# A change to a kernel

A Trainium2 kernel in raw Bass. Each change is traced through the code before it is run; then its result is given, and at the end why.

## The inputs

From the reference program:

~~~python
kernel_name = 'mk_seq_postln_d1_jaxref_r8_0e5d3e'
~~~

The reference program's inputs, by name, type and shape:

~~~text
L0_attn_x: float32 [4, 512, 128]
L0_attn_wq: float32 [128, 128]
L0_attn_wk: float32 [128, 128]
L0_attn_wv: float32 [128, 128]
L0_attn_wgq: float32 [128, 64]
L0_attn_wgk: float32 [128, 64]
L0_attn_wgv: float32 [128, 64]
L0_attn_r_out_w: float32 [64, 128]
L0_attn_gate_local_w: float32 [16, 8]
L0_attn_gate_remote_w: float32 [16, 8]
L0_attn_w_out: float32 [128, 128]
L0_ffn_W1: float32 [8, 128, 512]
L0_ffn_b1: float32 [8, 512]
L0_ffn_W2: float32 [8, 512, 128]
L0_ffn_b2: float32 [8, 128]
~~~

## The kernel

This version passes the check below. Parts that the changes do not touch are left out, as marked.

~~~python
from contextlib import ExitStack
import concourse.bass as bass
from concourse import mybir
ALU = mybir.AluOpType
ACT = mybir.ActivationFunctionType
AX = mybir.AxisListType
F32 = mybir.dt.float32
BF16 = mybir.dt.bfloat16
I32 = mybir.dt.int32
U32 = mybir.dt.uint32
P = 128
NEG = -1.0e30
ROUND = 12582912.0
def bass_windowed_latent_attention_hash_moe(
    nc, x, wq, wk, wv, wgq, wgk, wgv, r_out_w, gate_l, gate_r, w_out, W1, b1, W2, b2, out, seg,
):
    NB, S, D = x.shape
    H, HD = gate_l.shape
    LD = wgq.shape[1]
    LH = LD // HD
    W = 32
    NL = 64
    CH = S // NL
    LB = P // CH
    GO = 2 * P
    VG = W * 2 + 2 * 16
    E, _, F = W1.shape
    FC = F // P
    KT_ = S // P
    T = NB * KT_
    BLK = P // W
    HP = H // 2
    LP = LH // 2
    PW = 2 * HD + 2
    SCALE = float(HD) ** -0.5
    EPS = 1e-5
    SEG = seg.shape[0] // E
    XW = D + 1
    EARLY = T - KT_
    FULL = (EARLY * P - E * (P - 1) + P - 1) // P
    HEAD = FULL - 1
    WR = 3
    TS = 40
    GT = P // TS
    TT = -(-E // GT)
    LAST = (T * P + E * (P - TS - 1)) // P
    NT2 = LAST - FULL
    ENTRIES = NT2 + 1
    SLOTS = LAST + 1
    ORDER = [1, 2, 3, 0, 4, 5, 6, 7]
    with ExitStack() as ctx:
        def sb(name, shape, dt=F32):
            return ctx.enter_context(nc.sbuf_tensor(name, shape, dt))
        def bank(name, dt=F32):
            return ctx.enter_context(nc.psum_tensor(name, [P, 512], dt))
        def sem(name):
            return ctx.enter_context(nc.semaphore(name))
        x_tok = sb("x_tok", [P, T, D])
# ... lines 59 to 75 left out
        KT = sb("KT", [P, 2, S])
        QT = sb("QT", [P, 2, S])
# ... lines 78 to 80 left out
        GQT = sb("GQT", [P, 2, S])
# ... lines 82 to 107 left out
        before = sb("before", [P, P], BF16)
# ... lines 109 to 123 left out
        Z = E
# ... lines 125 to 140 left out
        table = sb("table", [1, ENTRIES, 4], I32)
        bound_table = sb("bound_table", [1, 2], I32)
        w1_s = sb("w1_s", [P, E + 1, F])
        w2_s = sb("w2_s", [P, E + 1, FC, D])
# ... lines 145 to 152 left out
        w1f = sb("w1f", [P, WR, 2, F])
        w1a, w1b, w2a, w2b = (sb(n, [P, F]) for n in ("w1a", "w1b", "w2a", "w2b"))
        xs = sb("xs", [P, D])
        xsT = sb("xsT", [P, P])
        ha = sb("ha", [P, FC, P])
        hb = sb("hb", [P, FC, P])
        hc = sb("hc", [P, FC, P])
        xb = sb("xb", [P, D])
# ... lines 161 to 167 left out
        xt = sb("xt", [P, TT, XW])
        xTt = sb("xTt", [P, E, TS])
        ysT = sb("ysT", [P, E, TS])
        y2t = sb("y2t", [P, TT, D])
        st2t = sb("st2t", [P, TT, 6])
        mv2t = sb("mv2t", [P, TT, 2])
        rstd2t = sb("rstd2t", [P, TT])
        yot = sb("yot", [P, TT, D])
        bS = [ctx.enter_context(nc.psum_tensor(f"bS{j}", [P, 1024], F32)) for j in range(2)]
        own = [bS[j][:].rearrange("p (z c) -> p z c", c=256)[:, 0:4:3, :] for j in range(2)]
        bT = bank("bT")
        bV = bank("bV")
        bJ = bank("bJ")
        bL = bank("bL")
        rT, rM, aT, wO = (bL[:, i * P:(i + 1) * P] for i in range(4))
        bA, bB, bX, bY = bS[0][:, 0:512], bS[0][:, 512:1024], bS[1][:, 0:512], bV
        slot_sum = [bS[1][:, 512:1024], bV, bT]
        slot_turn = [bJ, bT, bS[1][:, 512:1024]]
        slot_back = [bJ, bL, bJ]
        slot_hidden = [(ha, bA), (hb, bB), (hc, bX)]
        x_in = [sem(f"x_in{b}") for b in range(NB)]
        wk_in, wq_in, wgq_in, wg_in, wv_in, wo_in, g_in = (
            sem(n) for n in ("wk_in", "wq_in", "wgq_in", "wg_in", "wv_in", "wo_in", "g_in"))
        gmat_ok = sem("gmat_ok")
        ident_ok = sem("ident_ok")
        spare_ok = sem("spare_ok")
        heads_ok = sem("heads_ok")
        masks_ok = sem("masks_ok")
        vconst_ok = sem("vconst_ok")
        pj_ready = sem("pj_ready")
        pj_free = sem("pj_free")
# ... lines 199 to 232 left out
        full_ok = sem("full_ok")
# ... lines 234 to 238 left out
        first_in = sem("first_in")
        half_down = sem("half_down")
        w2a_ok = sem("w2a_ok")
        w2b_ok = sem("w2b_ok")
        xb_ok = sem("xb_ok")
        w1a_ok = sem("w1a_ok")
        w1b_ok = sem("w1b_ok")
        tail_in = [sem(f"tail_in{t}") for t in range(TT)]
        tail_up = sem("tail_up")
        tail_out = sem("tail_out")
# ... lines 249 to 263 left out
        table_ok = sem("table_ok")
# ... lines 265 to 274 left out
        up_b = sem("up_b")
        relu = sem("relu")
        relu_b = sem("relu_b")
        down = sem("down")
# ... lines 279 to 290 left out
        def behind_latent(t):
            b, k = divmod(t, KT_)
            return {0: [("xT", b + 1)], 1: [("Q", b + 1)]}.get(k, []) if b + 1 < NB else []
        def behind_remote(t):
            b, k = divmod(t, KT_)
            u = [("G", b + 1)] if k == 2 and b + 1 < NB else []
            if k == 1 and 2 <= b < NB:
                u.append(("R", b - 2))
            return u
        def behind_weighing(t):
            b, k = divmod(t, KT_)
            u = {0: [("K", b + 1)], 1: [("GQ", b + 1)]}.get(k, []) if b + 1 < NB else []
            if t == 2:
                u.append(("B", 0))
            return u
        def others(t):
            return behind_latent(t) + behind_remote(t) + behind_weighing(t)
# ... lines 308 to 310 left out
        for use in (first_uses + early_uses + [("V", 0)] + others(0)
                    + [u for t in range(1, T + 3) for u in [("R", NB - 2)] * (t == T - 1) + [("V", t)] * (t < T) + others(t)]):
            pj[use] = len(pj)
        early_bank = {("WT", 0): bS[0][:, 0:512], ("WG", 0): bS[0][:, 512:1024], ("K", 0): bT, ("Q", 0): bS[1][:, 0:512], ("GQ", 0): bV, ("G", 0): bL}
        block = ctx.enter_context(nc.Block())
        def load_table(eng, tab, entries, ready, most, least=0):
            eng.wait_ge(ready, 1)
            return [eng.value_load(tab[0:1, i:i + 1], min_val=least, max_val=most) for i in entries]
        rows1, experts1 = table1[:, 0, :], table1[:, 1, :]
        def load_bound(eng):
            return load_table(eng, bound_table, [0], table_ok, LAST, FULL + 1)[0]
        def entry_of(k):
            return nc.s_assert_within(k - FULL, 0, NT2 - 1,
                                      skip_runtime_bounds_check_because="the loop ends at the table's last entry")
        def first_expert(eng, name):
            kept_expert = eng.alloc_register(name)
            eng.reg_mov(kept_expert, load_table(eng, table[:, 0, :], [1], table_ok, E - 1)[0])
            return kept_expert
        def load_next(eng, k):
            at = entry_of(k)
            return eng.value_load(table[0:1, bass.ds(at, 1), 2:3].rearrange("a n c -> a (n c)"),
                                  min_val=0, max_val=E - 1)
        def groups_of(t):
            return range(t * GT, min((t + 1) * GT, E))
        def expand(eng, dst, src, mask, n):
            return eng.tensor_tensor(
                dst, src.unsqueeze(1).to_broadcast([src.shape[0], n, src.shape[1]]),
                mask.unsqueeze(2).to_broadcast([src.shape[0], n, src.shape[1]]), ALU.mult)
        @block.sync
        def _(sp):
            xr = x.rearrange("b (k p) d -> b p k d", p=P)
            def load_x(b):
                sp.dma_start(x_tok[:, b * KT_:(b + 1) * KT_, :], xr[b]).then_inc(x_in[b], 16)
# ... lines 344 to 356 left out
            for t in range(T):
# ... lines 358 to 363 left out
                if t >= T - E - 4:
                    e = t - (T - E - 4)
                    if e <= E:
                        sp.dma_start(w1_s[:, e, :], W1[e % E]).then_inc(f_in, 16)
                        sp.dma_start(w2_s[:, e, :, :], W2[e % E].rearrange("(c p) d -> p c d", p=P)).then_inc(f_in, 16)
            def load_full_weights(j):
                if j >= WR:
                    sp.wait_ge(up_b, j - WR + 1)
                for s in range(2):
                    sp.dma_start(w1f[:, j % WR, s, :].unsqueeze(1),
                                 W1[bass.ds((experts[j] + s) % E, 1)].rearrange("e p f -> p e f")).then_inc(w1f_in[j % WR], 16)
            rows, experts = [], []
            for j in range(FULL):
                rows += load_table(sp, rows1, [j], full_ok, E * SEG - P)
                if j == 0:
                    experts += load_table(sp, experts1, [j], full_ok, E - 1)
                    load_full_weights(j)
                    sp.wait_ge(scattered, 16 * EARLY)
                sp.dma_start(xrow[:, j * XW:(j + 1) * XW], seg[bass.ds(rows[j], P), :]).then_inc(full_in[j], 16)
                if 1 <= j + 1 < WR:
                    experts += load_table(sp, experts1, [j + 1], full_ok, E - 1)
                    load_full_weights(j + 1)
            for j in range(WR, FULL):
                experts += load_table(sp, experts1, [j], full_ok, E - 1)
                load_full_weights(j)
            sp.sem_inc(tile_in, 16 * FULL)
            sp.sem_inc(kept, 16 * FULL)
            def load_tile(k, row):
                sp.wait_ge(kept, k * 16)
                sp.wait_ge(xT_up, k)
                sp.dma_start(xs[:], seg[bass.ds(row, P), 0:D]).then_inc(tile_in, 16)
                sp.dma_start(xrow[:, bass.ds(k * XW, XW)], seg[bass.ds(row, P), :]).then_inc(kept, 16)
            tail = load_table(sp, tail_table, range(E), tails_ok, E * SEG - TS)
            last = load_bound(sp)
            e = load_table(sp, table[:, 0, :], [1], table_ok, E - 1)[0]
            for s, w1_to, w2_to in ((0, w1a, w2a), (1, w1b, w2b)):
                a = (e + s) % E
                sp.dma_start(w1_to[:].unsqueeze(1),
                             W1[bass.ds(a, 1)].rearrange("e p f -> p e f")).then_inc(first_in, 16)
                sp.dma_start(w2_to[:].rearrange("p (c d) -> p c d", c=FC),
                             W2[bass.ds(a, 1)].rearrange("e (c p) d -> p (e c) d", p=P)).then_inc(first_in, 16)
            sp.wait_ge(scattered_late, 16 * KT_)
            for g in range(E):
                h = (g % GT) * TS
                sp.dma_start(xt[h:h + TS, g // GT, :], seg[bass.ds(tail[g], TS), :]).then_inc(tail_in[g // GT], 16)
            with sp.Fori(FULL, last) as k:
                at = entry_of(k)
                load_tile(k, sp.value_load(table[0:1, bass.ds(at, 1), 0:1].rearrange("a n c -> a (n c)"),
                                           min_val=0, max_val=E * SEG - P))
            sp.wait_ge(xT_up, last)
            sp.dma_start(xs[:], seg[(E - 1) * SEG:(E - 1) * SEG + P, 0:D]).then_inc(tile_in, 16)
        @block.gpsimd
        def _(pool):
            count = [0]
            def link(ins):
                count[0] += 1
                ins.then_inc(pool_step, 1)
                pool.wait_ge(pool_step, count[0])
            def keep(v, base, pattern, mult, fill=0.0):
                link(nc.gpsimd.affine_select(out=v, in_=v, compare_op=ALU.is_ge, fill=fill, base=base,
                                             pattern=pattern, channel_multiplier=mult))
            link(nc.gpsimd.memset(ident[:], 0.0))
            nc.gpsimd.affine_select(out=ident[:], in_=ident[:], compare_op=ALU.not_equal, fill=1.0, base=0,
                                    pattern=[[-1, P]], channel_multiplier=1).then_inc(ident_ok, 1)
# ... lines 428 to 444 left out
            def latent_constants():
                link(nc.gpsimd.memset(headmask[:], 1.0 / CH))
                keep(headmask[:], 0, [[-LB, LH], [0, HD]], 1)
                keep(headmask[:], LB - 1, [[LB, LH], [0, HD]], -1)
            def negated_identity():
                link(nc.gpsimd.memset(minus[:], 0.0))
                nc.gpsimd.affine_select(out=minus[:], in_=minus[:], compare_op=ALU.not_equal, fill=-1.0, base=0,
                                        pattern=[[-1, P]], channel_multiplier=1).then_inc(minus_ok, 1)
            def latent_counts():
                link(nc.gpsimd.tensor_scalar(
                    GVx[:, :, :, :, 2 * HD:].rearrange("p q m a c -> p (q m) a c"),
                    headmask[:].rearrange("p (a c d) -> p a c d", c=2, d=HD)[:, :, :, 0].unsqueeze(1).to_broadcast(
                        [P, 2 * KT_, LP, 2]), float(CH), None, ALU.mult))
# ... lines 458 to 477 left out
            def slot_shares():
                link(nc.gpsimd.memset(share[:], 0.0))
                for i, first in enumerate((0, 1, 1 - E)):
                    ins = nc.gpsimd.affine_select(out=share[:], in_=share[:], compare_op=ALU.not_equal, fill=1.0,
                                                  base=first, pattern=[[1, E], [0, TS]], channel_multiplier=-1)
                    if i < 2:
                        link(ins)
                    else:
                        ins.then_inc(share_ok, 1)
            def gate_columns():
                pool.wait_ge(g_in, 32)
                for q in range(2):
                    nc.gpsimd.tensor_scalar(gmat[:, q * H:(q + 1) * H], blk16[:], gcol[:, q:q + 1], None,
                                            ALU.mult).then_inc(gmat_ok, 1)
            def expand_k(t):
                b, k = divmod(t, KT_)
                if k == 0:
                    pool.wait_ge(pj_free, pj[("K", b)] + 1)
                expand(nc.gpsimd, Kx[:, b % 2, :, W + k * P:W + (k + 1) * P], KT[:, b % 2, k * P:(k + 1) * P],
                       slot4[:], 4).then_inc(kx_done, 1)
# ... lines 498 to 513 left out
            def layernorm(t):
                q = t % 2
                pool.wait_ge(stats, t + 1)
                link(nc.gpsimd.tensor_scalar(rstd[:, q, :], mv[:, q, 1:2], EPS, None, ALU.add))
                ins = nc.gpsimd.tensor_tensor(rstd[:, q, :], rstd[:, q, :], half[:, 0:1], ALU.pow)
                if t == T - 1:
                    ins.then_inc(rstd_ok, 1)
                    return
                link(ins)
                nc.gpsimd.tensor_scalar(x1[:, t, 0:D], y[:, q, :], mv[:, q, 0:1], rstd[:, q, :],
                                        ALU.subtract, ALU.mult).then_inc(ln_done, 1)
            def scatter(c, rows, done):
                pool.wait_ge(placed, c + 1)
                if c == 0:
                    pool.wait_ge(padded, 16)
                for t in rows:
                    pool.wait_ge(ln_done, t + 1)
                    nc.gpsimd.indirect_dma_start(seg, bass.IndirectOffsetOnAxis(ap=pos[:, t:t + 1], axis=0),
                                                 x1[:, t, :], None).then_inc(done, 16)
            latent_constants()
            gate_columns()
# ... lines 535 to 564 left out
            def deviation(k):
                s = min(k, FULL - 1) if isinstance(k, int) else FULL - 1
                pool.wait_ge(bn2, k + 1)
                nc.gpsimd.tensor_tensor(rstd2[:, s:s + 1], mv2[:, s, 1:2], half[:, 1:2], ALU.add).then_inc(rs_eps, 1)
                pool.wait_ge(rs_eps, k + 1)
                nc.gpsimd.tensor_tensor(rstd2[:, s:s + 1], rstd2[:, s:s + 1], half[:, 0:1], ALU.pow).then_inc(rs_ok, 1)
            def store(k, at):
                pool.wait_ge(out_in, k * 16)
                nc.gpsimd.tensor_copy(idx[:], at.bitcast(U32)).then_inc(idx_ok, 1)
                pool.wait_ge(table_ok, 1)
                pool.wait_ge(idx_ok, k + 1)
                pool.wait_ge(yo_ok, k + 1)
                nc.gpsimd.indirect_dma_start(
                    rows_out, bass.IndirectOffsetOnAxis(ap=idx[:], axis=0), yo[:, FULL - 1, :], None,
                    bounds_check=T * P - 1, oob_is_err=False).then_inc(out_in, 16)
# ... lines 580 to 597 left out
            def tail_deviation(t):
                pool.wait_ge(tail_bn2, t + 1)
                n = len(groups_of(t)) * TS
                nc.gpsimd.tensor_tensor(rstd2t[0:n, t:t + 1], mv2t[0:n, t, 1:2], half[0:n, 1:2], ALU.add).then_inc(tail_eps, 1)
                pool.wait_ge(tail_eps, t + 1)
                nc.gpsimd.tensor_tensor(rstd2t[0:n, t:t + 1], rstd2t[0:n, t:t + 1], half[0:n, 0:1],
                                        ALU.pow).then_inc(tail_rs, 1)
            def tail_store(t):
                n = len(groups_of(t)) * TS
                pool.wait_ge(tail_in[t], 16 * len(groups_of(t)))
                pool.wait_ge(tail_yo, t + 1)
                nc.gpsimd.indirect_dma_start(
                    rows_out, bass.IndirectOffsetOnAxis(ap=xt[0:n, t, D:XW].bitcast(U32), axis=0), yot[0:n, t, :], None,
                    bounds_check=T * P - 1, oob_is_err=False).then_inc(tail_stored, 16)
# ... lines 612 to 617 left out
            tail_store(2)
            pool.wait_ge(table_ok, 1)
            pool.wait_ge(out_in, last * 16)
            pool.wait_ge(tail_stored, 16 * TT)
        @block.scalar
        def _(act):
# ... lines 624 to 669 left out
            def exp(t, j):
# ... lines 671 to 678 left out
                if j < 2:
                    nc.scalar.activation(Pr[:, t % 2, j, :].rearrange("p (z c) -> p z c", z=2), own[j], ACT.Exp,
                                         scale=SCALE).then_inc(exped[j], 1)
                else:
                    n = (k + 1) * P
                    nc.scalar.activation(Pr[:, t % 2, 2, 0:n], bS[0][:, 256:256 + n], ACT.Exp,
                                         scale=SCALE).then_inc(exped[2], 1)
            def turned_copy(t, j):
                u = 3 * t + j
                act.wait_ge(turned, u + 1)
                if t >= 1:
                    act.wait_ge(pv_done, u - 2)
                m = 4 if j < 2 else t % KT_ + 1
                nc.scalar.copy(PTs[:, j, 0:m, :],
                               bT[:, 0:m * P].rearrange("p (c q) -> p c q", c=m)).then_inc(turned_out, 1)
            act.wait_ge(ident_ok, 1)
            nc.scalar.activation(warm[:], ident[0:1, 0:1], ACT.Exp)
            act.wait_ge(vconst_ok, 1)
            for use in first_uses + early_uses:
                take(use)
            def relus(dst, src, k, sem_up, bias_of, n, begin=0):
                act.wait_ge(sem_up, k + 1)
                for c in range(begin, n):
                    nc.scalar.activation(dst[:, c, :], src[:, c * P:(c + 1) * P], ACT.Relu,
                                         bias=bias_of(c)).then_inc(relu, 1)
            def columns_copy(k):
                act.wait_ge(xT_up, k + 1)
                nc.scalar.copy(xsT[:], bX[:, 0:P]).then_inc(xT_out, 1)
            for t in range(T + 3):
                if t >= 3:
                    act.wait_ge(attT_up, t - 2)
                    nc.scalar.copy(attT[:], aT).then_inc(attT_out, 1)
                for j in range(2):
                    if 1 <= t <= T:
                        turned_copy(t - 1, j)
                if t == T - 1:
                    take(("R", NB - 2))
                if t < T:
                    take(("V", t))
                if 2 <= t < T + 2:
                    act.wait_ge(remT_up, t - 1)
                    nc.scalar.copy(remT[:], rT).then_inc(remT_out, 1)
                if t == T + 1:
                    for s in (w1a_ok, w1b_ok, w2a_ok, w2b_ok):
                        act.sem_inc(s, FULL + 1)
                    act.sem_inc(half_down, FULL)
                    experts = load_table(act, experts1, [0, 1], full_ok, E - 1)
                if 1 <= t <= T:
                    turned_copy(t - 1, 2)
                if t < T:
                    exp(t, 0)
                for use in behind_latent(t):
                    take(use)
                if t < T:
                    exp(t, 2)
                    exp(t, 1)
                for use in behind_remote(t) + behind_weighing(t):
                    take(use)
            columns_copy(0)
            act.wait_ge(b1c_ok, 1)
            def bias_of(e):
                return lambda c: b1c[:, bass.ds(e * FC + c, 1)]
            def bias_at(e):
                return lambda c: b1c[:, e * FC + c:e * FC + c + 1]
            relus(ha, bA, 0, up_a, bias_of(experts[0]), FC)
            for j in range(FULL):
                if j + 1 < FULL:
                    columns_copy(j + 1)
                    relus(hb, bB, j, up_b, bias_of(experts[j] + 1), FC)
                    if j + 2 < FULL:
                        experts += load_table(act, experts1, [j + 2], full_ok, E - 1)
                    relus(ha, bA, j + 1, up_a, bias_of(experts[j + 1]), FC)
                    act.wait_ge(down, j + 1)
                    nc.scalar.copy(fsum[:, j, :], bY[:, 0:D]).then_inc(f_out, 1)
            relus(hb, bB, HEAD, up_b, bias_of(experts[HEAD] + 1), FC // 2)
            columns_copy(FULL)
            relus(hb, bB, HEAD, up_b, bias_of(experts[HEAD] + 1), FC, FC // 2)
            for t in range(TT):
                n = len(groups_of(t))
                act.wait_ge(tail_up, t + 1)
                nc.scalar.copy(xTt[:, t * GT:t * GT + n, :],
                               slot_turn[t][:, 0:n * TS].rearrange("p (g r) -> p g r", g=n)).then_inc(tail_out, 1)
            act.wait_ge(down, FULL)
            nc.scalar.copy(fsum[:, HEAD, :], bY[:, 0:D]).then_inc(f_out, 1)
            w1v = w1_s[:].rearrange("p e f -> p (e f)")
            w2v = w2_s[:].rearrange("p e c d -> p (e c d)")
            last = load_bound(act)
            act.wait_ge(f_in, 32 * (E + 1))
            kept_expert = first_expert(act, "act_expert")
            with act.Fori(FULL, last) as k:
                e = act.snap(kept_expert, min_val=0, max_val=E - 1)
                act.wait_ge(up_a, k + 1)
                act.wait_ge(full_ok, 1)
                for c in range(FC):
                    nc.scalar.activation(ha[:, c, :], bA[:, c * P:(c + 1) * P], ACT.Relu,
                                         bias=bias_of(e)(c)).then_inc(relu, 1)
                after = load_next(act, k)
                act.reg_mov(kept_expert, after)
                act.wait_ge(full_ok, 1)
                nc.scalar.copy(w1a[:], w1v[:, bass.ds(after * F, F)]).then_inc(w1a_ok, 1)
                act.wait_ge(up_b, k + 1)
                act.wait_ge(full_ok, 1)
                nc.scalar.copy(w1b[:], w1v[:, bass.ds(after * F + F, F)]).then_inc(w1b_ok, 1)
                act.wait_ge(half_down, k + 1)
                act.wait_ge(full_ok, 1)
                nc.scalar.copy(w2a[:], w2v[:, bass.ds(after * F, F)]).then_inc(w2a_ok, 1)
                act.wait_ge(down, k + 1)
                act.wait_ge(full_ok, 1)
                nc.scalar.copy(w2b[:], w2v[:, bass.ds(after * F + F, F)]).then_inc(w2b_ok, 1)
            for i, e in enumerate(ORDER):
                h, src = slot_hidden[i % 3]
                act.wait_ge(slot_up, i + 1)
                if i >= 3:
                    act.wait_ge(slot_down, i - 2)
                for c in range(FC):
                    nc.scalar.activation(h[:, c, 0:2 * TS], src[:, c * 2 * TS:(c + 1) * 2 * TS], ACT.Relu,
                                         bias=bias_at(e)(c)).then_inc(slot_relu, 1)
        @block.vector
        def _(dve):
            count = [0]
            def link(ins):
                count[0] += 1
                ins.then_inc(dve_step, 1)
                dve.wait_ge(dve_step, count[0])
# ... lines 803 to 822 left out
            def latent_masks(q):
                nc.vector.tensor_copy(GQT[LD:, q, :].rearrange("p (n c) -> p n c", c=CH),
                                      ident[LD:, LD:].unsqueeze(2).to_broadcast([LD, NL, CH])).then_inc(latent_ok, 1)
                nc.vector.tensor_copy(
                    GKx[LD:, q, :, :, :],
                    neg64[LD:, :].rearrange("p (m l) -> p m l", l=LB).unsqueeze(2).to_broadcast(
                        [LD, KT_, LH, LB])).then_inc(latent_ok, 1)
# ... lines 830 to 835 left out
            def pooled(b):
                dve.wait_ge(pj_free, pj[("xT", b)] + 1)
                link(nc.vector.tensor_reduce(xp[:, b % 2, :], xT[:, b % 2, W:].rearrange("p (n c) -> p n c", c=CH),
                                             AX.X, ALU.add))
                if b >= 1:
                    dve.wait_ge(pj_ready, pj[("G", b - 1)] + 1)
                nc.vector.tensor_copy(xph[:], xp[:, b % 2, :].rearrange("p (m l) -> p m l", l=LB).unsqueeze(2)
                                      .to_broadcast([P, KT_, LH, LB])).then_inc(xp_done, 1)
            def gates(t):
                dve.wait_ge(pj_free, pj[("V", t)] + 1)
                g = gat[:, t % KT_, :]
                link(nc.vector.tensor_scalar(g, gex[:, t % 2, :], 1.0, None, ALU.add))
                nc.vector.reciprocal(g, g).then_inc(gates_ok, 1)
# ... lines 849 to 879 left out
            def gate(t):
                q, b, k = t % 2, t // KT_, t % KT_
                dve.wait_ge(rem_up, t + 1)
                if t >= 1:
                    dve.wait_ge(attT_up, t)
                link(nc.vector.tensor_tensor(
                    att0[:].rearrange("p (h d) -> p h d", d=HD), rM.rearrange("p (h d) -> p h d", d=HD),
                    gat[:, k, H:].unsqueeze(2).to_broadcast([P, H, HD]), ALU.mult))
                nc.vector.tensor_tensor(att[:], att0[:], loc[:, q, :], ALU.add).then_inc(gated, 1)
            def residual(t):
                q = t % 2
                dve.wait_ge(proj_up, t + 1)
                if t >= 2:
                    dve.wait_ge(ln_done, t - 1)
                ins = nc.vector.tensor_tensor(y[:, q, :], wO, x_tok[:, t, :], ALU.add)
                ins.then_inc(summed, 1)
                dve.wait_ge(summed, t + 1)
                link(nc.vector.bn_stats(st[:, q, :], y[:, q, :]))
                nc.vector.bn_aggr(mv[:, q, :], st[:, q, :]).then_inc(stats, 1)
            def mark_rounded(c):
                m = len(chunks[c])
                dve.wait_ge(ln_done, chunks[c].stop)
                v = x1[:, chunks[c].start:chunks[c].stop, :]
                link(nc.vector.tensor_tensor(tsum[:, 0:m], v[:, :, 0], v[:, :, 1], ALU.add))
                link(nc.vector.tensor_scalar(near[:, 0:m], tsum[:, 0:m], ROUND, -ROUND, ALU.add, ALU.add))
                link(nc.vector.tensor_tensor(off[:, 0:m], near[:, 0:m], tsum[:, 0:m], ALU.subtract))
            def mark_truncated(c):
                m = len(chunks[c])
                nc.vector.tensor_scalar(over[:, 0:m], off[:, 0:m], 0.0, None, ALU.is_gt)
                link(nc.vector.tensor_scalar(frac[:, 0:m], off[:, 0:m], 0.0, None, ALU.not_equal))
                link(nc.vector.tensor_tensor(near[:, 0:m], near[:, 0:m], over[:, 0:m], ALU.subtract))
                link(nc.vector.scalar_tensor_tensor(frac[:, 0:m], tsum[:, 0:m], 0.0, frac[:, 0:m], ALU.is_lt, ALU.mult))
                link(nc.vector.tensor_tensor(near[:, 0:m], near[:, 0:m], frac[:, 0:m], ALU.add))
            def mark_group(c):
                m = len(chunks[c])
                link(nc.vector.tensor_scalar(off[:, 0:m], near[:, 0:m], 1.0 / E, 3.0 - 0.5 + 0.5 / E, ALU.mult, ALU.add))
                link(nc.vector.tensor_scalar(off[:, 0:m], off[:, 0:m], ROUND, -ROUND, ALU.add, ALU.add))
                link(nc.vector.scalar_tensor_tensor(near[:, 0:m], off[:, 0:m], -float(E), near[:, 0:m],
                                                    ALU.mult, ALU.add))
                nc.vector.tensor_tensor(onehot[:, 0:m, :], near[:, 0:m].unsqueeze(2).to_broadcast([P, m, E]),
                                        efl[:, E:2 * E].unsqueeze(1).to_broadcast([P, m, E]),
                                        ALU.is_equal).then_inc(marked, 1)
            def mark(c):
                mark_rounded(c)
                mark_truncated(c)
                mark_group(c)
# ... lines 926 to 940 left out
            def running(rows):
                src, dst, d = rows[0], rows[1], 1
                while d <= E:
                    link(nc.vector.tensor_tensor(dst[:, Z:], src[:, Z:], src[:, Z - d:Z + E + 1 - d], ALU.add))
                    src, dst, d = dst, (rows[2] if dst is rows[1] else rows[1]), 2 * d
                return src
            def full_tiles():
                dve.wait_ge(jrow_ok, 1)
                n, m = full[:, 0, :], full[:, 1, :]
                link(nc.vector.scalar_tensor_tensor(m[:, Z + 1:], nextrow[0:1, :], 1.0 / P, tile_scale[:, 0, :],
                                                    ALU.mult, ALU.add))
                link(nc.vector.tensor_scalar(n[:, Z + 1:], m[:, Z + 1:], ROUND, -ROUND, ALU.add, ALU.add))
                upto = running([n, m, full[:, 2, :]])
                link(nc.vector.tensor_scalar(upto[:, Z:], upto[:, Z:], float(FULL), None, ALU.min))
                return upto
            def take_tiles(upto):
                link(nc.vector.tensor_tensor(taken[:], upto[:, Z + 1:], upto[:, Z:Z + E], ALU.subtract))
            def spread(v, n):
                return v.unsqueeze(1).to_broadcast([1, n, E])
            def along(i, n):
                return jrow[:, i, 0:n].unsqueeze(2).to_broadcast([1, n, E])
            def full_rows(upto):
                n = FULL
                ends = spread(upto[:, Z + 1:], n)
                row, expert = found1[:, 0, :], found1[:, 1, :]
                link(nc.vector.tensor_tensor(reached[:, 0:n, :], ends, along(0, n), ALU.is_le))
                nc.vector.tensor_reduce(expert, reached[:, 0:n, 0:E - 1], AX.X, ALU.add)
                link(nc.vector.tensor_tensor(cover[:, 0:n, :], reached[:, 0:n, :], ends, ALU.mult))
                link(nc.vector.tensor_reduce(gone[:], cover[:, 0:n, :], AX.X, ALU.max))
                link(nc.vector.scalar_tensor_tensor(row, gone[:], -float(P), jrow[:, 1, 0:n], ALU.mult, ALU.add))
                link(nc.vector.scalar_tensor_tensor(row, expert, float(SEG), row, ALU.mult, ALU.add))
                nc.vector.tensor_copy(table1[:], found1[:]).then_inc(full_ok, 1)
            def count_tiles():
                link(nc.vector.tensor_scalar(tiles[:, 3, 0:E], nextrow[0:1, :], -float(TS), None, ALU.add))
# ... lines 975 to 1044 left out
            take_tiles(upto)
            experts += load_table(dve, experts1, [4], full_ok, E - 1)
            count_tiles()
            dve.wait_ge(b2_ok, 2)
            b2f = b2s[:].rearrange("p e d -> p (e d)")
            def moments(k, s):
                dve.wait_ge(y_ok, k + 1)
                nc.vector.bn_stats(st2[:], y2[:, s, :]).then_inc(bn1, 1)
                dve.wait_ge(table_ok, 1)
                dve.wait_ge(bn1, k + 1)
                nc.vector.bn_aggr(mv2[:, s, :], st2[:]).then_inc(bn2, 1)
            def full_sum(j):
                dve.wait_ge(f_out, j + 1)
                nc.vector.tensor_tensor(ysum[:], fsum[:, j, :], b2f[:, bass.ds(experts[j] * D, D)],
                                        ALU.add).then_inc(biased, 1)
            def finish(s):
                nc.vector.tensor_scalar(yo[:, s, :], y2[:, s, :], mv2[:, s, 0:1], rstd2[:, s:s + 1],
                                        ALU.subtract, ALU.mult).then_inc(yo_ok, 1)
            def column_copy(k):
                dve.wait_ge(xT_up, k + 1)
                dve.wait_ge(up_b, k)
                nc.vector.tensor_copy(xsT[:], bX[:, 0:P]).then_inc(xT_out, 1)
            finished = 0
            for j in range(FULL):
                full_sum(j)
                dve.wait_ge(full_in[j], 16)
                dve.wait_ge(biased, j + 1)
                nc.vector.scalar_tensor_tensor(y2[:, j, :], ysum[:], 0.5, xrow[:, j * XW:j * XW + D], ALU.mult,
                                               ALU.add).then_inc(y_ok, 1)
                moments(j, j)
                for _ in range(j - 1 if j in (2, 3) else 0):
                    dve.wait_ge(rs_ok, finished + 1)
                    finish(finished)
                    finished += 1
            while finished < HEAD:
                dve.wait_ge(rs_ok, finished + 1)
                finish(finished)
                finished += 1
            dve.sem_inc(relu_b, FULL * FC)
            dve.sem_inc(xb_ok, FULL)
            last1 = load_table(dve, bound_table, [1], table_ok, LAST - 1, FULL)[0]
            kept_expert = first_expert(dve, "dve_expert")
            with dve.Fori(HEAD, last1) as last:
                k = last + 1
                e = dve.snap(kept_expert, min_val=0, max_val=E - 1)
                dve.wait_ge(up_b, k + 1)
                dve.wait_ge(down, k)
                for c in range(FC):
                    nc.vector.tensor_scalar(hb[:, c, :], bB[:, c * P:(c + 1) * P],
                                            b1c[:, bass.ds(e * FC + FC + c, 1)], 0.0, ALU.add, ALU.max).then_inc(relu_b, 1)
                column_copy(k + 1)
                dve.wait_ge(out_in, last * 16)
                dve.wait_ge(rs_ok, k)
                finish(FULL - 1)
                dve.wait_ge(kept, k * 16 + 16)
                dve.wait_ge(y_ok, k)
                nc.vector.scalar_tensor_tensor(xb[:], b2f[:, bass.ds(e * D, D)], 0.5, xrow[:, bass.ds(k * XW, D)],
                                               ALU.mult, ALU.add).then_inc(xb_ok, 1)
                dve.reg_mov(kept_expert, load_next(dve, k))
                dve.wait_ge(down, k + 1)
                dve.wait_ge(xb_ok, k + 1)
                nc.vector.scalar_tensor_tensor(y2[:, FULL - 1, :], bL[:, 0:D], 0.5, xb[:], ALU.mult,
                                               ALU.add).then_inc(y_ok, 1)
                moments(k, FULL - 1)
            dve.wait_ge(table_ok, 1)
            dve.wait_ge(out_in, last1 * 16)
            dve.wait_ge(rs_ok, last1 + 1)
            finish(FULL - 1)
            def tail_flatten(t):
                n = len(groups_of(t))
                dve.wait_ge(slot_down, max(ORDER.index((g + s) % E) for g in groups_of(t) for s in range(2)) + 1)
                nc.vector.tensor_copy(ysT[:, t * GT:t * GT + n, :],
                                      slot_sum[t][:, 0:n * TS].rearrange("p (g r) -> p g r", g=n)).then_inc(tail_flat, 1)
            def tail_moments(t):
                n = len(groups_of(t)) * TS
                dve.wait_ge(tail_in[t], 16 * len(groups_of(t)))
                dve.wait_ge(tail_back, t + 1)
                nc.vector.scalar_tensor_tensor(y2t[0:n, t, :], slot_back[t][0:n, 0:D], 0.5, xt[0:n, t, 0:D], ALU.mult,
                                               ALU.add).then_inc(tail_y, 1)
                dve.wait_ge(tail_y, t + 1)
                nc.vector.bn_stats(st2t[0:n, t, :], y2t[0:n, t, :]).then_inc(tail_bn1, 1)
                dve.wait_ge(tail_bn1, t + 1)
                nc.vector.bn_aggr(mv2t[0:n, t, :], st2t[0:n, t, :]).then_inc(tail_bn2, 1)
            def tail_finish(t):
                n = len(groups_of(t)) * TS
                dve.wait_ge(tail_rs, t + 1)
                nc.vector.tensor_scalar(yot[0:n, t, :], y2t[0:n, t, :], mv2t[0:n, t, 0:1], rstd2t[0:n, t:t + 1],
                                        ALU.subtract, ALU.mult).then_inc(tail_yo, 1)
# ... lines 1133 to 1142 left out
        def _(pe):
            mm = nc.tensor.matmul
            def half_heads(w, c):
                return w[:].rearrange("p (a c d) -> p a c d", c=2, d=HD)[:, :, c, :]
# ... lines 1147 to 1281 left out
            def turn(t, j):
                u = 3 * t + j
                pe.wait_ge(exped[j], t + 1)
                if u >= 1:
                    pe.wait_ge(turned_out, u)
                for c in range(4 if j < 2 else t % KT_ + 1):
                    last = nc.tensor.transpose(bT[:, c * P:(c + 1) * P], Pr[:, t % 2, j, c * P:(c + 1) * P], ident[:])
                last.then_inc(turned, 1)
# ... lines 1290 to 1312 left out
            def keep_busy(n):
                for _ in range(n):
                    mm(bJ[:, 0:256], spare[:, 0:P], spare[:, 0:256], start=True, stop=True)
            def rank_last():
                n = NB - 1
                pe.wait_ge(marked, n + 1)
                pe.wait_ge(placed, n)
                oh = onehot[:].rearrange("p k e -> p (k e)")
                mm(bJ[:, 0:KT_ * E], before[:], oh, start=True, stop=False, skip_group_check=True)
                for i in range(1, KT_ + 1):
                    last = mm(bJ[:, i * E:(KT_ + 1) * E], ones[:], oh[:, 0:(KT_ + 1 - i) * E], start=False,
                              stop=(i == KT_), skip_group_check=True)
                last.then_inc(ranked, 1)
            def columns(k):
                if isinstance(k, int) and k < FULL:
                    pe.wait_ge(full_in[k], 16)
                    if k >= 1:
                        pe.wait_ge(xT_out, k)
                    nc.tensor.transpose(bX[:, 0:P], xrow[:, k * XW:k * XW + D], ident[:]).then_inc(xT_up, 1)
                else:
                    pe.wait_ge(tile_in, k * 16 + 16)
                    pe.wait_ge(xT_out, k)
                    nc.tensor.transpose(bX[:, 0:P], xs[:], ident[:]).then_inc(xT_up, 1)
            def up(bank_of, k, w, done):
                pe.wait_ge(xT_out, k + 1)
                for c in range(FC):
                    last = mm(bank_of(c)[:, c * P:(c + 1) * P], w[:, c * P:(c + 1) * P], xsT[:], start=True, stop=True)
                last.then_inc(done, 1)
            w2f = w2_s[:].rearrange("p e c d -> p (e c d)")
            def up_full(j, s):
                if s == 0:
                    pe.wait_ge(w1f_in[j % WR], 32 * (j // WR + 1))
                up(lambda c: bB if s else bA, j, w1f[:, j % WR, s, :], up_b if s else up_a)
            def down_full(j, s):
                if s == 0 and j >= 1:
                    pe.wait_ge(f_out, j)
                h = hb if s else ha
                for c in range(FC):
                    pe.wait_ge(relu, (2 * j + s) * FC + c + 1)
                    last = mm(bY[:, 0:D], h[:, c, :], w2f[:, bass.ds((experts[j] + s) * F + c * P, P)],
                              start=(s == 0 and c == 0), stop=(s == 1 and c == FC - 1))
                if s:
                    last.then_inc(down, 1)
            pe.wait_ge(spare_ok, 1)
            for _ in range(7):
# ... lines 1358 to 1425 left out
            def more_experts(js):
                experts.extend(load_table(pe, experts1, js, full_ok, E - 1))
            pe.wait_ge(f_in, 32 * (E + 1))
            experts = load_table(pe, experts1, [0, 1], full_ok, E - 1)
            up_full(0, 0)
            up_full(0, 1)
            for j in range(FULL):
# ... lines 1433 to 1435 left out
                if j + 1 < FULL:
                    up_full(j + 1, 0)
                else:
                    columns(FULL)
                if j + 2 < FULL:
                    more_experts([j + 2])
                down_full(j, 1)
                if j == 0:
                    rank_last()
                if j + 1 < FULL:
                    up_full(j + 1, 1)
                if j == FULL - 2:
                    last = load_bound(pe)
            for t in range(TT):
                n = len(groups_of(t)) * TS
                pe.wait_ge(tail_in[t], 16 * len(groups_of(t)))
                nc.tensor.transpose(slot_turn[t][:, 0:n], xt[0:n, t, 0:D], ident[0:n, 0:n]).then_inc(tail_up, 1)
            pe.wait_ge(summed, T)
            pe.wait_ge(first_in, 64)
            with pe.Fori(FULL, last) as k:
                pe.wait_ge(w1a_ok, k + 1)
                up(lambda c: bA, k, w1a, up_a)
                pe.wait_ge(w1b_ok, k + 1)
                up(lambda c: bB, k, w1b, up_b)
                pe.wait_ge(y_ok, k)
                pe.wait_ge(w2a_ok, k + 1)
                by_act = k * FC + FULL * FC
                for c in range(FC):
                    pe.wait_ge(relu, by_act + c + 1)
                    i = mm(bL[:, 0:D], ha[:, c, :], w2a[:, c * P:(c + 1) * P], start=(c == 0), stop=False)
                i.then_inc(half_down, 1)
                columns(k + 1)
                pe.wait_ge(w2b_ok, k + 1)
                for c in range(FC):
                    pe.wait_ge(relu_b, k * FC + c + 1)
                    i = mm(bL[:, 0:D], hb[:, c, :], w2b[:, c * P:(c + 1) * P], start=False, stop=(c == FC - 1))
                i.then_inc(down, 1)
            HF = P // 2
            def slot_pass_up(i):
                e = ORDER[i]
                dst = slot_hidden[i % 3][1]
                if i >= 3:
                    pe.wait_ge(slot_relu, FC * (i - 2))
                if e == 0:
                    cols = xTt[:, 0:E:E - 1, :]
                else:
                    cols = xTt[:, e - 1:e + 1, :].rearrange("p g r -> p (g r)")
                for c in range(FC):
                    for h in range(2):
                        to = dst[h * HF:(h + 1) * HF, c * 2 * TS:(c + 1) * 2 * TS]
                        last_up = mm(to.rearrange("p (g r) -> p g r", g=2) if e == 0 else to,
                                     w1_s[:, e, c * P + h * HF:c * P + (h + 1) * HF], cols, start=True, stop=True)
                last_up.then_inc(slot_up, 1)
            def slot_pass_down(i):
                e = ORDER[i]
                hid = slot_hidden[i % 3][0]
                groups = (0, E - 1) if e == 0 else (e - 1, e)
                parts = [(groups[0], 0), (groups[1], 1)] if e % GT == 0 else [(groups[0], 0)]
                for c in range(FC):
                    pe.wait_ge(slot_relu, FC * i + c + 1)
                    for g, q in parts:
                        n = TS if len(parts) == 2 else 2 * TS
                        at = (g % GT) * TS
                        for h in range(2):
                            last_down = mm(slot_sum[g // GT][h * HF:(h + 1) * HF, at:at + n],
                                           w2_s[:, e, c, h * HF:(h + 1) * HF], hid[:, c, q * TS:q * TS + n],
                                           start=False, stop=False, skip_group_check=True)
                last_down.then_inc(slot_down, 1)
            def slot_biases(t):
                gs = groups_of(t)
                mm(slot_sum[t][:, 0:len(gs) * TS], b2q[:],
                   share[:, gs.start:gs.stop, :].rearrange("p g r -> p (g r)"), start=True, stop=False,
                   skip_group_check=True)
            def turn_back(t):
                n = len(groups_of(t)) * TS
                pe.wait_ge(tail_flat, t + 1)
                if t == 1:
                    pe.wait_ge(y_ok, last)
                if t == 2:
                    pe.wait_ge(tail_y, 1)
                nc.tensor.transpose(slot_back[t][0:n, 0:D],
                                    ysT[:, t * GT:t * GT + len(groups_of(t)), :].rearrange("p g r -> p (g r)"),
                                    ident[:]).then_inc(tail_back, 1)
            pe.wait_ge(b2q_in, 16)
            pe.wait_ge(share_ok, 1)
            pe.wait_ge(f_out, FULL)
            pe.wait_ge(tail_out, TT)
            for t in range(TT):
                slot_biases(t)
# ... lines 1525 to 1537 left out
_INS = ["L0_attn_x", "L0_attn_wq", "L0_attn_wk", "L0_attn_wv", "L0_attn_wgq", "L0_attn_wgk", "L0_attn_wgv",
        "L0_attn_r_out_w", "L0_attn_gate_local_w", "L0_attn_gate_remote_w", "L0_attn_w_out",
        "L0_ffn_W1", "L0_ffn_b1", "L0_ffn_W2", "L0_ffn_b2"]
def kernel(**inputs):
# ... lines 1542 to 1547 left out
    for name in _INS:
        a = _np.ascontiguousarray(inputs[name])
        arrays[f"in_{name}"] = a
        args.append(nc.dram_tensor(f"in_{name}", a.shape, _mybir.dt.from_np(a.dtype), kind="ExternalInput").ap())
    shape = inputs["L0_attn_x"].shape
    args.append(nc.dram_tensor("out0", shape, F32, kind="ExternalOutput").ap())
    n = shape[0] * shape[1]
    experts = inputs["L0_ffn_W1"].shape[0]
    args.append(nc.dram_tensor("groups", (experts * (n + P), P + 1), F32, kind="Internal").ap())
# ... lines 1557 to 1560 left out
~~~

## The check

Each version is built for the chip and then run in the instruction-level simulator with its race detector on. The run must end, and the outputs must be finite and agree with the reference within bounds. A version can fail by a data race, a semaphore race, a deadlock, NaN or inf, wrong values, a read of memory that it has not written, or a refusal by the build. The simulator fills memory that was never written with NaN and refuses most reads of bytes that still belong to an earlier tile.

## Change 1, to the kernel above

~~~diff
--- before.py
+++ after.py
@@ -40,6 +40,7 @@
     FULL = (EARLY * P - E * (P - 1) + P - 1) // P
     HEAD = FULL - 1
     WR = 3
+    BA = FC // 2
     TS = 40
     GT = P // TS
     TT = -(-E // GT)
@@ -180,7 +181,7 @@
         bJ = bank("bJ")
         bL = bank("bL")
         rT, rM, aT, wO = (bL[:, i * P:(i + 1) * P] for i in range(4))
-        bA, bB, bX, bY = bS[0][:, 0:512], bS[0][:, 512:1024], bS[1][:, 0:512], bV
+        bA, bB, bX, bY, bC = bS[0][:, 0:512], bS[0][:, 512:1024], bS[1][:, 0:512], bV, bT
         slot_sum = [bS[1][:, 512:1024], bV, bT]
         slot_turn = [bJ, bT, bS[1][:, 512:1024]]
         slot_back = [bJ, bL, bJ]
@@ -396,20 +397,32 @@
             tail = load_table(sp, tail_table, range(E), tails_ok, E * SEG - TS)
             last = load_bound(sp)
             e = load_table(sp, table[:, 0, :], [1], table_ok, E - 1)[0]
-            for s, w1_to, w2_to in ((0, w1a, w2a), (1, w1b, w2b)):
-                a = (e + s) % E
+            sp.sem_inc(w2a_ok, 16 * FULL)
+            sp.sem_inc(w2b_ok, 16 * FULL)
+            def load_w2(to, e, done):
+                sp.dma_start(to[:].rearrange("p (c d) -> p c d", c=FC),
+                             W2[bass.ds(e, 1)].rearrange("e (c p) d -> p (e c) d", p=P)).then_inc(done, 16)
+            for s, w1_to in ((0, w1a), (1, w1b)):
                 sp.dma_start(w1_to[:].unsqueeze(1),
-                             W1[bass.ds(a, 1)].rearrange("e p f -> p e f")).then_inc(first_in, 16)
-                sp.dma_start(w2_to[:].rearrange("p (c d) -> p c d", c=FC),
-                             W2[bass.ds(a, 1)].rearrange("e (c p) d -> p (e c) d", p=P)).then_inc(first_in, 16)
+                             W1[bass.ds((e + s) % E, 1)].rearrange("e p f -> p e f")).then_inc(first_in, 16)
+            load_w2(w2a, e, w2a_ok)
+            load_w2(w2b, (e + 1) % E, w2b_ok)
+            row = load_table(sp, table[:, 0, :], [0], table_ok, E * SEG - P)[0]
+            last1 = load_table(sp, bound_table, [1], table_ok, LAST - 1, FULL)[0]
             sp.wait_ge(scattered_late, 16 * KT_)
+            load_tile(FULL, row)
             for g in range(E):
                 h = (g % GT) * TS
                 sp.dma_start(xt[h:h + TS, g // GT, :], seg[bass.ds(tail[g], TS), :]).then_inc(tail_in[g // GT], 16)
-            with sp.Fori(FULL, last) as k:
-                at = entry_of(k)
-                load_tile(k, sp.value_load(table[0:1, bass.ds(at, 1), 0:1].rearrange("a n c -> a (n c)"),
-                                           min_val=0, max_val=E * SEG - P))
+            with sp.Fori(FULL, last1) as k:
+                at = entry_of(k) + 1
+                row, e = [sp.value_load(table[0:1, bass.ds(at, 1), i:i + 1].rearrange("a n c -> a (n c)"),
+                                        min_val=0, max_val=most) for i, most in ((0, E * SEG - P), (1, E - 1))]
+                sp.wait_ge(half_down, k + 1)
+                load_w2(w2a, e, w2a_ok)
+                load_tile(k + 1, row)
+                sp.wait_ge(down, k + 1)
+                load_w2(w2b, (e + 1) % E, w2b_ok)
             sp.wait_ge(xT_up, last)
             sp.dma_start(xs[:], seg[(E - 1) * SEG:(E - 1) * SEG + P, 0:D]).then_inc(tile_in, 16)
         @block.gpsimd
@@ -719,7 +732,7 @@
                     act.wait_ge(remT_up, t - 1)
                     nc.scalar.copy(remT[:], rT).then_inc(remT_out, 1)
                 if t == T + 1:
-                    for s in (w1a_ok, w1b_ok, w2a_ok, w2b_ok):
+                    for s in (w1a_ok, w1b_ok):
                         act.sem_inc(s, FULL + 1)
                     act.sem_inc(half_down, FULL)
                     experts = load_table(act, experts1, [0, 1], full_ok, E - 1)
@@ -778,13 +791,11 @@
                 nc.scalar.copy(w1a[:], w1v[:, bass.ds(after * F, F)]).then_inc(w1a_ok, 1)
                 act.wait_ge(up_b, k + 1)
                 act.wait_ge(full_ok, 1)
+                for c in range(BA):
+                    nc.scalar.activation(hb[:, c, :], bB[:, c * P:(c + 1) * P], ACT.Relu,
+                                         bias=bias_of(e + 1)(c)).then_inc(relu, 1)
+                act.wait_ge(full_ok, 1)
                 nc.scalar.copy(w1b[:], w1v[:, bass.ds(after * F + F, F)]).then_inc(w1b_ok, 1)
-                act.wait_ge(half_down, k + 1)
-                act.wait_ge(full_ok, 1)
-                nc.scalar.copy(w2a[:], w2v[:, bass.ds(after * F, F)]).then_inc(w2a_ok, 1)
-                act.wait_ge(down, k + 1)
-                act.wait_ge(full_ok, 1)
-                nc.scalar.copy(w2b[:], w2v[:, bass.ds(after * F + F, F)]).then_inc(w2b_ok, 1)
             for i, e in enumerate(ORDER):
                 h, src = slot_hidden[i % 3]
                 act.wait_ge(slot_up, i + 1)
@@ -1080,7 +1091,7 @@
                 dve.wait_ge(rs_ok, finished + 1)
                 finish(finished)
                 finished += 1
-            dve.sem_inc(relu_b, FULL * FC)
+            dve.sem_inc(relu_b, FULL * (FC - BA))
             dve.sem_inc(xb_ok, FULL)
             last1 = load_table(dve, bound_table, [1], table_ok, LAST - 1, FULL)[0]
             kept_expert = first_expert(dve, "dve_expert")
@@ -1089,8 +1100,8 @@
                 e = dve.snap(kept_expert, min_val=0, max_val=E - 1)
                 dve.wait_ge(up_b, k + 1)
                 dve.wait_ge(down, k)
-                for c in range(FC):
-                    nc.vector.tensor_scalar(hb[:, c, :], bB[:, c * P:(c + 1) * P],
+                for c in range(BA, FC):
+                    nc.vector.tensor_scalar(hb[:, c, :], bC[:, c * P:(c + 1) * P],
                                             b1c[:, bass.ds(e * FC + FC + c, 1)], 0.0, ALU.add, ALU.max).then_inc(relu_b, 1)
                 column_copy(k + 1)
                 dve.wait_ge(out_in, last * 16)
@@ -1451,23 +1462,26 @@
                 pe.wait_ge(tail_in[t], 16 * len(groups_of(t)))
                 nc.tensor.transpose(slot_turn[t][:, 0:n], xt[0:n, t, 0:D], ident[0:n, 0:n]).then_inc(tail_up, 1)
             pe.wait_ge(summed, T)
-            pe.wait_ge(first_in, 64)
+            pe.wait_ge(first_in, 32)
             with pe.Fori(FULL, last) as k:
                 pe.wait_ge(w1a_ok, k + 1)
                 up(lambda c: bA, k, w1a, up_a)
                 pe.wait_ge(w1b_ok, k + 1)
-                up(lambda c: bB, k, w1b, up_b)
+                up(lambda c: bB if c < BA else bC, k, w1b, up_b)
                 pe.wait_ge(y_ok, k)
-                pe.wait_ge(w2a_ok, k + 1)
-                by_act = k * FC + FULL * FC
+                pe.wait_ge(w2a_ok, k * 16 + 16)
+                by_act = k * (FC + BA) + FULL * (FC - BA)
                 for c in range(FC):
                     pe.wait_ge(relu, by_act + c + 1)
                     i = mm(bL[:, 0:D], ha[:, c, :], w2a[:, c * P:(c + 1) * P], start=(c == 0), stop=False)
                 i.then_inc(half_down, 1)
                 columns(k + 1)
-                pe.wait_ge(w2b_ok, k + 1)
+                pe.wait_ge(w2b_ok, k * 16 + 16)
                 for c in range(FC):
-                    pe.wait_ge(relu_b, k * FC + c + 1)
+                    if c < BA:
+                        pe.wait_ge(relu, by_act + FC + c + 1)
+                    else:
+                        pe.wait_ge(relu_b, k * (FC - BA) + c - BA + 1)
                     i = mm(bL[:, 0:D], hb[:, c, :], w2b[:, c * P:(c + 1) * P], start=False, stop=(c == FC - 1))
                 i.then_inc(down, 1)
             HF = P // 2
~~~

### Trace

1. Hunks in order.
- `BA = FC // 2` is added, and `bC` is a new name for PSUM bank `bT`.
- SP: W2 for `w2a`/`w2b` now comes by DMA, counted by `w2a_ok`/`w2b_ok` in 16s. `first_in` carries two DMAs. The first tile load is hoisted, and the loop runs FULL..last1 reading table entry k-FULL+1.
- ACT prologue: the `sem_inc` of `w2a_ok`/`w2b_ok` is dropped.
- ACT loop: relu of `hb` chunks 0..BA-1 from `bB` is added. The `w2a`/`w2b` copies and their `half_down`/`down` waits are removed.
- DVE: the `relu_b` base changes, and chunks BA..FC-1 are read from `bC`.
- PE: `first_in` 32, second up pass split between `bB` and `bC`, new thresholds on `w2a_ok`, `w2b_ok`, `relu`, `relu_b`.

2. W2 semaphores. SP adds 16*FULL, then 16 per DMA. At k=FULL, PE waits for `k * 16 + 16` = 16(FULL+1), met only by the complete first DMA. SP issues the next `w2a` load after `half_down` >= k+1, so PE has already passed its wait and finished reading `w2a`. `w2b` follows `down` >= k+1 in the same way. One DMA per semaphore is in flight, so no partial count can pass. `half_down` starts from ACT's FULL, and PE's first increment follows ACT relu work, so that base is ordered before it.

3. Relu counts. Before the loop `relu` is 2*FC*FULL. `by_act` at k=FULL is FULL*(FC+BA)+FULL*(FC-BA) = 2*FC*FULL. Each trip adds FC for `ha` and BA for `hb`, matching `by_act + FC + c + 1`. With FC=4 (`bA` holds 512 columns in chunks of 128) and BA=2, trip FULL+1 starts 6 higher: correct. `relu_b` starts at 2*FULL, gains 2 per trip, and is awaited at 2k+1 and 2k+2. These agree on the last trip too.

4. SP loop and deadlock. Can `columns(k + 1)` starve? At k=FULL PE needs `tile_in` 16(FULL+2). SP's trip k=FULL waits `half_down` FULL+1, which PE raises before `columns`, then `load_tile(FULL+1)` needs `kept` 16(FULL+1) and `xT_up` FULL+1, both already due. In a middle trip the pattern repeats. On the last trip k=last-1 SP is past its loop and issues the dummy `xs` load after `xT_up` >= last, giving 16(last+1). The hoisted `load_tile(FULL, row)` waits only for `xT_up` FULL, from the static part, and follows `scattered_late`. No cycle appears. Entry k-FULL+1 is at most last-1-FULL, inside the table. How column 1 of later entries is filled lies in lines left out.

5. Removed ACT waits. Can ACT overwrite `ha` while PE still reads it? ACT waits `up_a` >= k+1, and that matmul follows the previous trip's down matmuls in PE order. The Trainium skill's TensorE page states that MATMULs start and complete in program order, so those reads are over. ACT's new `hb` write waits `up_b` >= k+1, later still. `w1b` is overwritten after `up_b` as before, and `w1a` after `up_a`. The first DMA into `w1a`/`w1b` is covered by PE's `first_in` 32.

6. The value `e` on ACT is used after `act.reg_mov(kept_expert, after)`. It was produced by `snap` at the top of the trip, which makes a value independent of later rewrites of the register. `bias_of(e + 1)(c)` addresses `b1c` column (e+1)*FC+c, the same column DVE used as `e * FC + FC + c`. Operands are a ScalarE read of PSUM and an SBUF write, both legal.

7. Banks inside the loop. ACT reads `bB`, DVE reads `bC`: different banks. PE rewrites both on trip k+1 only after its down pass waited `relu` and `relu_b` for every chunk of trip k. After the loop, `slot_biases(2)` writes `bT`, again behind those waits. The steady state is ordered.

8. Entry to the loop: who used `bT` last? `slot_turn = [bJ, bT, bS[1][:, 512:1024]]`, so PE's tail transpose t=1 writes `bT[:, 0:120]` (GT=3, TS=40). ACT then reads it: `act.wait_ge(tail_up, t + 1)` and `nc.scalar.copy(xTt..., slot_turn[t]...)`, raising `tail_out` to 2 on completion. Does PE wait for that copy before its first write to `bC`?

PE's waits after the transposes are these:
- `summed` T, a DVE event of the attention phase;
- `first_in` 32, DMAs;
- `w1a_ok` FULL+1, already given by ACT's `sem_inc(s, FULL + 1)` at t == T+1;
- `xT_out` FULL+1, given by `columns_copy(FULL)`, which ACT executes before the second half of the `hb` relus and before any tail copy;
- `w1b_ok` FULL+1, also already given.

`pe.wait_ge(tail_out, TT)` stands only after the loop. `y_ok` and `relu` waits come after the second up pass, so ACT's loop relus do not help.

9. Consequence at k=FULL. PE issues chunks 2 and 3 into `bT[:, 256:512]` with nothing ordering them after ACT's read of `bT[:, 0:120]`. The columns are disjoint, so no byte is overwritten, but both span the same partitions of one bank. The skill's PSUM page says two engines on one bank and quadrant collide even at disjoint columns, and that guarding must be by bank. Before the change the first trip wrote `bA`, `bB` and `bL`, none of them a tail transpose bank, so the late `tail_out` wait sufficed. `pe.wait_ge(summed, T)` shows the same concern: DVE's last read of `wO` is at `bL` columns 384..511, while the loop writes columns 0..127 of that bank.

Could timing hide it? ACT reaches the t=1 copy after the `bJ` copy, while PE goes through transpose t=2, four matmuls into `bA` and two into `bB`. Actual overlap is therefore uncertain, but no semaphore makes the order.

10. Weighing. Counts, DMA reuse, the SP loop and the register value hold on the printed lines. The one open access is PE's first `bC` write against ACT's tail copy from `bT`, an unordered bank conflict. It would be met on entry to the loop, and its disjoint bytes leave some chance that a check working by bytes or by actual overlap stays silent. The forecast is a data race of the PSUM bank kind.

Verdict before the run: it fails with a data race (chance of passing: 15 in 100).

### Result

The version failed with a data race.

~~~text
PsumBankConflict: PSUM bank conflict (core 0): PE WRITE(bT) and the earlier Activation READ(bT) both use PSUM bank 4, partitions 0-31, and nothing orders them: the earlier instruction is Activation instruction #261 and engine PE is only synchronized with Activation instructions through #259.
Prior Instruction I-1903 : ACT TensorCopy wait:S[tail_up]>=2 out=[dt.float32@xTt_set+120:[[320, 128], [1, 120]]] in=[dt.float32@bT_set:[[512, 128], [1, 120]]]  update:S[tail_out]++1
Current Instruction I-6092 :  PE Matmult out=[dt.float32@bT_set+256:[[512, 128], [1, 128]]] in=[dt.float32@xsT_set:[[128, 128], [1, 128]], dt.float32@w1b_set+256:[[512, 128], [1, 128]]] start_tensor_calc=True stop_tensor_calc=True tile_size=(128, 128) tile_position=(0, 0) 
~~~

## Trying a fix

Steps 8 and 9 found this fault. Activation #261 (I-1903) is the tail copy after `tail_up` >= 2, reading `bT` columns 0..119. I-6092 is chunk 2 of the second up pass, from `w1b`, writing `bT` from column 256 with PE synchronized only through #259. PE needs `tail_out` before that write.

~~~diff
--- before.py
+++ after.py
@@ -1464,4 +1464,5 @@
             pe.wait_ge(summed, T)
             pe.wait_ge(first_in, 32)
+            pe.wait_ge(tail_out, TT)
             with pe.Fori(FULL, last) as k:
                 pe.wait_ge(w1a_ok, k + 1)
~~~

The new wait puts all tail copies before any loop matmul, so the first `bC` write follows the read of `bT`. PE has already issued every transpose those copies need, and ACT needs nothing from the loop to reach them, so no cycle arises. The counts are unchanged. The remaining risks are faults hidden behind this one: column 1 of later table entries, filled in left-out lines, and the SP loop at `last1` = FULL. Chance of passing: 85 in 100.

The patched version passed the check.

The pass confirms that the added wait closes the only fault the run reported; the patched version was not run on a chip. It cures the fault but adds more order than needed: `TT` also holds PE for the third tail copy, whose bank `bS[1][:, 512:1024]` the loop does not touch, and holds back the `bA` and `bB` matmuls too. `pe.wait_ge(tail_out, 2)` before the first `bC` matmul would order the pair that the message names. The patch also makes the `tail_out` wait after the loop redundant.

## Why change 1 failed

The skill's PSUM page gives the rule: accesses of two engines to one bank and quadrant must be ordered, whatever the columns. Before the change the loop wrote `bA`, `bB`, `bL` and `bX`, none of them a bank of the tail transposes, so `pe.wait_ge(tail_out, TT)` after the loop was enough. On a chip an actual overlap would raise `PSUM_COLLISION` and could corrupt ACT's read.

The trace in hindsight. The forecast was right. Step 8 decided it, by listing PE's waits between the tail transposes and the first `bC` matmul, and step 9 named the same-bank rule. Two steps have small omissions. Step 9 names `bA`, `bB` and `bL` as the banks that the first trip wrote before the change and leaves out `bX`, which `columns(k + 1)` writes; `bX` is not a tail transpose bank either, so its conclusion stands. Step 4 says that the hoisted `load_tile(FULL, row)` waits only for `xT_up`; it also waits for `kept` 16*FULL, which SP's own `sem_inc` has already given. The result settles step 10's doubt whether disjoint columns would keep the checker silent: they do not. Step 4 left the filling of the later table entries to omitted lines; the patched version keeps the same loads and passed.

To carry over. When a loop starts using a PSUM bank under a new name, list every earlier use of that bank under its other names, and check that the loop's first access to it is ordered after every earlier access, read or write, that another engine makes to the same quadrants of that bank, even at disjoint columns.
